# A change to a kernel

A Trainium2 kernel in raw Bass. Each change is traced through the code before it is run; then its result is given, and at the end why.

## The inputs

The reference program's inputs, by name, type and shape:

~~~text
x: float32 [16, 128, 128]
cond_64: float32 [16, 64]
mask_BxS_bf1: bool [16, 128]
L0_cond_wt: float32 [8, 128]
L0_cond_wg: float32 [8, 64]
L0_cond_w_gate: float32 [8, 128, 64]
L0_cond_w_up: float32 [8, 128, 64]
L0_cond_w_down: float32 [8, 64, 128]
L0_cond_sw_gate: float32 [128, 128]
L0_cond_sw_up: float32 [128, 128]
L0_cond_sw_down: float32 [128, 128]
L1_cond_g_norm: float32 [128]
L1_cond_Wq: float32 [128, 1024]
L1_cond_Wkv: float32 [128, 128]
L1_cond_q_scale: float32 [64]
L1_cond_k_scale: float32 [64]
L1_cond_null_attn_bias: float32 [16]
L1_cond_w0: float32 [1, 128]
L1_cond_b0: float32 [128]
L1_cond_g0: float32 [128]
L1_cond_w1: float32 [128, 128]
L1_cond_b1: float32 [128]
L1_cond_g1: float32 [128]
L1_cond_w2: float32 [128, 16]
L1_cond_b2: float32 [16]
L1_cond_Wout: float32 [1024, 128]
L1_cond_g_out: float32 [128]
~~~

## The kernel

This version passes the check below. Parts that the changes do not touch are left out, as marked.

~~~python
from contextlib import ExitStack
import numpy as np
import concourse.bass as bass
from concourse import mybir
F32 = mybir.dt.float32
BF16 = mybir.dt.bfloat16
F16 = mybir.dt.float16
U8 = mybir.dt.uint8
ALU = mybir.AluOpType
ACT = mybir.ActivationFunctionType
AX = mybir.AxisListType
B, T, H = 16, 128, 128
E, M = 8, 64
NH, D = 16, 64
EC = E * M // 128
MC = EC + 1
GB = 4
NG = B // GB
GT = GB * T
HG = 4
HGS = NH // HG
PAIRS = NH // 2
LN_EPS = 1e-5
NEG = -1e30
NORM_MIN = 1e-12
NORM_SCALE = 256.0
SLOPE = 0.01
REL = 2 * T - 1
C_IDENT, C_RANK, C_POS = 0, 128, 128 + B * E
C_FLIP, C_NSEL = C_POS + 1, C_POS + 129
CONST = C_NSEL + PAIRS * NH
C_FIRST, C_LAST = slice(0, C_FLIP), slice(C_FLIP, CONST)
ROWS = 6 * H + 2 * NH + 3 * D
def head_view(ap, g):
    v = ap.rearrange("p (G i r) -> p G r i", G=NH // 8, r=2)
    return v[:, g // 2, g % 2, :]
def build(nc, a, out):
    ctx = ExitStack()
    with ctx:
        def sb(name, shape, dt=F32):
            return ctx.enter_context(nc.sbuf_tensor(name, shape, dt))
        def psum(name, shape, dt=F32):
            return ctx.enter_context(nc.psum_tensor(name, shape, dt))
        def sem(name):
            return ctx.enter_context(nc.semaphore(name))
# ... lines 46 to 120 left out
        qT = sb("qT", [128, PAIRS, T])
# ... lines 122 to 144 left out
        scratch = nc.dram_tensor("relbias_scratch", (NH, REL), F32, kind="Internal").ap()
# ... lines 146 to 159 left out
        m_gs = sem("m_gs")
        t_s, t_pT, t_av, t_q, t_kv, t_qT, t_kT, t_oT, t_anT, t_out = (sem(n) for n in (
            "t_s", "t_pT", "t_av", "t_q", "t_kv", "t_qT", "t_kT", "t_oT", "t_anT", "t_out"))
        c_exp, c_pT, c_q2, c_kv, c_kk, c_kT, c_qT, c_oT, c_anT, c_lnq, c_lno, c_out = (sem(n) for n in (
            "c_exp", "c_pT", "c_q2", "c_kv", "c_kk", "c_kT", "c_qT", "c_oT", "c_anT", "c_lnq", "c_lno", "c_out"))
        e_s, e_mx, e_nm, e_pl, e_dn, e_on, e_sq, e_ss, e_nq, e_qh, e_nl, e_st, e_var, e_no, e_mr = (
            sem(n) for n in ("e_s", "e_mx", "e_nm", "e_pl", "e_dn", "e_on", "e_sq", "e_ss", "e_nq", "e_qh", "e_nl",
                             "e_st", "e_var", "e_no", "e_mr"))
        settled = sem("settled")
        g_xn, g_bias, g_v, g_o = (sem(n) for n in ("g_xn", "g_bias", "g_v", "g_o"))
        block = ctx.enter_context(nc.Block())
        def settle(engine):
            engine.sem_inc(settled, 1)
        def live(m):
            return not isinstance(m, int) or 0 <= m < B
        def later(m):
            return not isinstance(m, int) or m > 0
        @block.sync
        def _(sp):
            def load(dst, src, s):
                sp.dma_start(dst, src).then_inc(s, 16)
# ... lines 181 to 216 left out
            def store(m):
                sp.wait_ge(g_o, 2 * m + 2)
                sp.dma_start(out[bass.ds(m, 1)].rearrange("o t h -> (o t) h"), ores[:]).then_inc(d_out, 16)
            with sp.Fori(0, B) as m:
                store(m)
            sp.wait_ge(d_out, 16 * B)
        L_ROUTE, L_POS, L_MOE, L_ATT = 16 * 3, 16 * 4, 16 * 7, 16 * 10
        GATE, UP = (bk[1], bk[2], bk[1], bk[2], bk[0]), (bk[3], bk[4], bk[3], bk[4], bq[:, 1, :])
        CB, Y = bk[5], bq[:, 0, :]
        @block.tensor
        def _(pe):
# ... lines 228 to 232 left out
            def logits(g):
                pe.wait_ge(one["a_xT"], g + 1)
                for b in range(g * GB, (g + 1) * GB):
                    last = mm(bk[5][:, b * E:(b + 1) * E], xT[:, b * T:(b + 1) * T], wtT[:], start=False,
                              stop=(b == B - 1), skip_group_check=True)
                if g == NG - 1:
                    last.then_inc(one["p_lg"], 1)
            pe.wait_ge(one["v_wt"], 3)
            mm(bk[0][0:B, 64:64 + E], condT[:], wgT[:], start=True, stop=True).then_inc(one["p_gl"], 1)
            for g in range(NG):
# ... lines 243 to 246 left out
                if g == 0:
                    pe.wait_ge(one["v_gld"], 1)
                    pe.wait_ge(one["v_ones"], 1)
                    mm(bk[5][:, 0:B * E], ones[0:B, :], gl[:].rearrange("p b e -> p (b e)"), start=True, stop=False,
                       skip_group_check=True)
                else:
                    logits(g - 1)
            logits(NG - 1)
# ... lines 255 to 259 left out
            def gate_up(q, c):
                x_q = xT[:, bass.ds(q * GT, GT)]
                first = isinstance(q, int) and q == 0
                if c in (2, 3):
                    read = MC * q + c - 1
                elif not first:
                    read = MC * q if c == EC else MC * q - 2 + c
                if c in (2, 3) or not first:
                    pe.wait_ge(m_lk, read)
                mm(GATE[c][:], wg[:, c, :], x_q, start=True, stop=True).then_inc(m_gate, 1)
                if c in (2, 3) or not first:
                    pe.wait_ge(m_hu, read)
                mm(UP[c][:], wu[:, c, :], x_q, start=True, stop=True).then_inc(m_up, 1)
            def coefficients(q, c):
                if c > 0 or not isinstance(q, int) or q > 0:
                    pe.wait_ge(m_h, EC * q + c)
                settle(pe)
                mm(CB[:], esel[:, c, :], cT[:, bass.ds(q * GT, GT)], start=True, stop=True).then_inc(m_cb, 1)
            def down(q, c):
                if c < EC:
                    pe.wait_ge(m_h, EC * q + c + 1)
                else:
                    pe.wait_ge(m_hu, MC * q + MC)
                if c == 0:
                    if not isinstance(q, int) or q > 0:
                        pe.wait_ge(m_x1, q)
                    mm(Y, zrow[:, 0:128], zrow[:], start=True, stop=False, skip_group_check=True)
# ... lines 287 to 311 left out
                    pe.wait_ge(one["a_fro"], 1)
                    mm(bq[:, 1, 0:1], ones[:], fro[:, 1:2], start=True, stop=True).then_inc(one["p_fro"], 1)
                if c == 4:
                    pe.wait_ge(one["v_relT"], 2)
                    pe.wait_ge(one["v_fro"], 1)
                gate_up(0, c)
                if c < EC:
                    coefficients(0, c)
                down(0, c - 2)
            with pe.Fori(1, NG) as q:
                for c in range(MC):
                    gate_up(q, c)
                    if c < EC:
                        coefficients(q, c)
                    if c >= 2:
                        down(q, c - 2)
                    else:
                        down(q - 1, c + 3)
            down(NG - 1, 3)
            down(NG - 1, 4)
            SB, PTB, OB, MB, XB = (bk[0], bk[1]), bk[2], bk[3], bk[4], bk[5]
            def scores(m, g):
                if not live(m):
                    return
                pe.wait_ge(c_qT, 2 * m + 1 + g // 2)
                pe.wait_ge(c_kT, m + 1)
                if later(m) or g >= 2:
                    pe.wait_ge(e_s, 4 * m + g - 1)
                half = slice(D * (g % 2), D * (g % 2) + D)
                for i in range(HG):
                    last = mm(SB[g % 2][:, i * T:(i + 1) * T], qT[half, HG * (g // 2) + i, :], kT[half, :],
                              start=True, stop=True)
                last.then_inc(t_s, 1)
            def probs_T(m, g):
                if not live(m):
                    return
                pe.wait_ge(c_exp, 4 * m + g + 1)
                if later(m) or g >= 1:
                    pe.wait_ge(e_pl, 4 * m + g)
                for i in range(HG):
                    last = tr(PTB[:, i * T:(i + 1) * T], pr[:, g % 2, i, :], ident)
                last.then_inc(t_pT, 1)
            def values(m, g):
                if not live(m):
                    return
                pe.wait_ge(e_pl, 4 * m + g + 1)
                pe.wait_ge(g_v, 2 * m + 2)
                if later(m) or g >= 1:
                    pe.wait_ge(e_on, 4 * m + g)
                for i in range(HG):
                    o = OB[:, i * (D + 1):(i + 1) * (D + 1)]
                    mm(o, pTh[:, g % 2, i, :], vaug[:, 0, :], start=True, stop=False)
                    mm(o, pTh[:, g % 2, i, :], vaug[:, 1, :], start=False, stop=False)
                    last = mm(o, pTl[:, g % 2, i, :], vaug[:, 0, :], start=False, stop=True)
                last.then_inc(t_av, 1)
            def queries(m, half):
                if not live(m):
                    return
                pe.wait_ge(g_xn, m + 1)
                if later(m):
                    pe.wait_ge(c_qT, 2 * m - 1 + half)
                mm(bq[:, half, :], xnb[:], wq[:, half * 512:(half + 1) * 512], start=True, stop=True).then_inc(t_q, 1)
            def keys_values(m):
                if not live(m):
                    return
                pe.wait_ge(g_xn, m + 1)
                if later(m):
                    pe.wait_ge(c_kT, m)
                mm(MB[:, 0:NH + 2 * D], xnb[:], wkvn[:], start=True, stop=True).then_inc(t_kv, 1)
            def queries_T(m, half):
                if not live(m):
                    return
                pe.wait_ge(e_qh, 2 * m + half + 1)
                for c in range(4):
                    cc = 4 * half + c
                    last = tr(bq[:, half, c * T:(c + 1) * T], qh[:, 2 * cc:2 * cc + 2, :].rearrange("p h d -> p (h d)"),
                              ident)
                last.then_inc(t_qT, 1)
            def keys_T(m):
                if not live(m):
                    return
                pe.wait_ge(c_kk, m + 1)
                if not isinstance(m, int) or m > 1:
                    pe.wait_ge(c_anT, m - 1)
                tr(MB[:, 0:T], kk[:].rearrange("p r d -> p (r d)"), ident).then_inc(t_kT, 1)
            def outputs_T(m, half):
                if not live(m):
                    return
                pe.wait_ge(e_on, 4 * m + 2 * half + 2)
                if half == 1:
                    pe.wait_ge(c_oT, 2 * m + 1)
                elif later(m):
                    pe.wait_ge(c_out, m)
                for c in range(4 * half, 4 * half + 4):
                    last = tr(XB[:, (c % 4) * T:(c % 4 + 1) * T], on[:, 2 * c:2 * c + 2, :].rearrange("p h d -> p (h d)"),
                              ident)
                last.then_inc(t_oT, 1)
            def null_weights_T(m):
                if not live(m):
                    return
                pe.wait_ge(e_on, 4 * m + 4)
                if live(m + 2):
                    pe.wait_ge(c_kv, m + 3)
                else:
                    pe.wait_ge(c_kT, B)
                tr(MB[0:NH, 256:256 + T], an[:], ident).then_inc(t_anT, 1)
            def project(m):
                if not live(m):
                    return
                pe.wait_ge(c_oT, 2 * m + 2)
                pe.wait_ge(c_anT, m + 1)
                for c in range(PAIRS):
                    mm(XB[:, 0:H], oT[:, c, :], wo[:, c, :], start=(c == 0), stop=False)
                mm(XB[:, 0:H], anT[:], nvw[:], start=False, stop=True).then_inc(t_out, 1)
            def step(n):
                p, x = n - 1, n + 1
                outputs_T(p, 0)
                queries(x, 0)
                probs_T(n, 0)
                values(p, 3)
                queries(x, 1)
                scores(n, 3)
                keys_values(x)
                outputs_T(p, 1)
                null_weights_T(p)
                probs_T(n, 1)
                values(n, 0)
                project(p)
                queries_T(x, 0)
                keys_T(x)
                probs_T(n, 2)
                values(n, 1)
                scores(x, 0)
                queries_T(x, 1)
                scores(x, 1)
                values(n, 2)
                probs_T(n, 3)
                scores(x, 2)
            def normalised_T(g, bank):
                pe.wait_ge(m_xn, g + 2)
                for i in range(GB):
                    last = tr(bank[:, i * T:(i + 1) * T], xc[:, g * GB + i, :], ident)
                last.then_inc(one["p_xnT"], 1)
            def biases(g):
                if g >= 2:
                    pe.wait_ge(one["a_bias"], g - 1)
                mm((bk[0], bk[5])[g % 2][:], flip, biasr[:, g * HG:(g + 1) * HG, :].rearrange("p i t -> p (i t)"),
                   start=True, stop=True).then_inc(one["p_bias"], 1)
            pe.wait_ge(m_lk, MC * NG)
            pe.wait_ge(m_hu, MC * NG)
            for g in range(NG - 1):
                normalised_T(g, bk[1 + g])
            pe.wait_ge(d_bias, 16 * HGS)
            biases(0)
            pe.wait_ge(m_h, EC * NG)
            biases(1)
            pe.wait_ge(m_x1, NG)
            pe.wait_ge(one["v_wkvn"], 1)
            queries(0, 0)
            queries(0, 1)
            keys_values(0)
            biases(2)
            biases(3)
            pe.wait_ge(one["a_xnT"], 1)
            pe.wait_ge(one["g_nvblk"], 1)
            pe.wait_ge(one["a_wo"], 2)
            for c in range(PAIRS):
                last = mm(SB[1][0:NH, 0:H], nvblk[:, c, :], wo[:, c, :], start=(c == 0), stop=(c == PAIRS - 1))
            last.then_inc(one["p_nvw"], 1)
            keys_T(0)
            queries_T(0, 0)
            queries_T(0, 1)
            pe.wait_ge(one["a_bias"], HGS)
            scores(0, 0)
            pe.wait_ge(one["a_xnT"], NG - 1)
            pe.wait_ge(one["v_nvw"], 1)
            scores(0, 1)
            normalised_T(NG - 1, XB)
            scores(0, 2)
            pe.wait_ge(one["a_xnT"], NG)
            step(0)
            step(1)
            with pe.Fori(2, B - 1) as n:
                step(n)
            step(B - 1)
            step(B)
        @block.scalar
        def _(act):
            fn = nc.scalar.activation
            nc.scalar.preload_act_table_set("natural_log_exp_and_others")
            def rsqrt_seed(dst, tmp, src, s, base):
                fn(tmp, src, ACT.Ln).then_inc(s, 1)
                act.wait_ge(s, base + 1)
                fn(dst, tmp, ACT.Exp, scale=-0.5).then_inc(s, 1)
            def x_T(g):
                act.wait_ge(one["p_xT"], g + 1)
                fn(xT[:, g * GT:(g + 1) * GT], bk[1 + g][:], ACT.Copy).then_inc(one["a_xT"], 1)
            def deviation(k):
                act.wait_ge(one["v_lnp"], k)
                rsqrt_seed(pstat[:, 11:12], pstat[:, 10:11], pstat[:, 8:9], one["a_r1"], 2 * k - 2)
            def silu(k):
                act.wait_ge(one["v_hg"], k)
                fn(ph[:, 2, :], ph[:, 1, :], ACT.Exp, scale=-1.0).then_inc(one["a_e1"], 1)
# ... lines 515 to 524 left out
            def gate(q, c):
                act.wait_ge(m_gate, MC * q + c + 1)
                if not isinstance(q, int):
                    act.wait_ge(m_hu, MC * q - MC + c + 1)
                fn(gs[:, c, :], GATE[c][:], ACT.Copy, scale=SLOPE).then_inc(m_gs, 1)
# ... lines 530 to 536 left out
            gate(0, 3)
            act.wait_ge(one["v_fro"], 1)
            rsqrt_seed(fro[:, 4:5], fro[:, 3:4], fro[:, 2:3], one["a_fro"], 1)
            gate(0, 4)
            act.wait_ge(one["v_nk"], 1)
            rsqrt_seed(nulls[:, 2:3], nulls[:, 1:2], nulls[:, 0:1], one["a_nk"], 0)
            fn(wkvn[:, NH + D:], wkvn[:, NH + D:], ACT.Copy, scale=fro[:, 4:5]).then_inc(one["a_wo"], 1)
            act.wait_ge(one["v_fror"], 1)
            wo_all = wo[:].rearrange("p c n -> p (c n)")
            fn(wo_all, wo_all, ACT.Copy, scale=fro[:, 5:6]).then_inc(one["a_wo"], 1)
            def token_deviation(r):
                act.wait_ge(m_vr, 2 * r + 2)
                rsqrt_seed(rstd[:, 2, :], rstd[:, 1, :], rstd[:, 0, :], m_sd, 2 * r)
            with act.Fori(1, NG) as q:
                for c in range(MC):
                    gate(q, c)
                token_deviation(q - 1)
            PTB, OB, MB, XB = bk[2], bk[3], bk[4], bk[5]
            def exps(m, g):
                if not live(m):
                    return
                act.wait_ge(e_nm, 4 * m + g + 1)
                if later(m) or g >= 2:
                    act.wait_ge(t_pT, 4 * m + g - 1)
                if later(m):
                    act.wait_ge(e_on, 4 * m - 3 + g)
                hs = slice(HG * g, HG * g + HG)
                fn(pn[:, hs], pnd[:, hs], ACT.Exp)
                for i in range(HG):
                    last = fn(pr[:, g % 2, i, :], ssb[:, g % 2, i, :], ACT.Exp, bias=nm[:, HG * g + i:HG * g + i + 1])
                last.then_inc(c_exp, 1)
            def probs_T(m, g):
                if not live(m):
                    return
                act.wait_ge(t_pT, 4 * m + g + 1)
                if later(m) or g >= 2:
                    act.wait_ge(t_av, 4 * m + g - 1)
                fn(pTh[:, g % 2].rearrange("p i t -> p (i t)"), PTB[:], ACT.Copy).then_inc(c_pT, 1)
            def squared_queries(m, half):
                if not live(m):
                    return
                act.wait_ge(t_q, 2 * m + half + 1)
                if later(m):
                    act.wait_ge(e_sq, 3 * m - 2 + half)
                fn(q2[:, 8 * half:8 * half + 8].rearrange("p h d -> p (h d)"), bq[:, half, :],
                   ACT.Square).then_inc(c_q2, 1)
            def keys_values(m):
                if not live(m):
                    return
                act.wait_ge(t_kv, m + 1)
                if later(m):
                    act.wait_ge(g_v, 2 * m)
                    act.wait_ge(e_nl, 2 * m - 1)
                fn(kvs[:], MB[:, 0:NH + 2 * D], ACT.Copy).then_inc(c_kv, 1)
            def outputs_T(m, half):
                if not live(m):
                    return
                act.wait_ge(t_oT, 2 * m + half + 1)
                if later(m):
                    act.wait_ge(t_out, m)
                fn(oT[:, 4 * half:4 * half + 4, :].rearrange("p c t -> p (c t)"), XB[:], ACT.Copy).then_inc(c_oT, 1)
            def null_weights_T(m):
                if not live(m):
                    return
                act.wait_ge(t_anT, m + 1)
                if later(m):
                    act.wait_ge(t_out, m)
                fn(anT[:], MB[0:NH, 256:256 + T], ACT.Copy).then_inc(c_anT, 1)
            def norm_seeds(m):
                if not live(m):
                    return
                act.wait_ge(e_ss, m + 1)
                if later(m):
                    act.wait_ge(e_nq, 3 * m)
                rsqrt_seed(nw[:, 0, :], lns[:], ss[:], c_lnq, 2 * m)
            def unit_keys(m):
                if not live(m):
                    return
                act.wait_ge(e_nq, 3 * m + 3)
                if later(m):
                    act.wait_ge(t_kT, m)
                fn(kk[:], kvs[:, NH:NH + D].rearrange("p (o d) -> p o d", o=1).to_broadcast([128, 2, D]),
                   ACT.Copy, scale=nw[:, 2, NH:NH + 1]).then_inc(c_kk, 1)
            def keys_T(m):
                if not live(m):
                    return
                act.wait_ge(t_kT, m + 1)
                if later(m):
                    act.wait_ge(t_s, 4 * m)
                fn(kT[:], MB[:, 0:T], ACT.Copy, scale=ksc8[:, 0:1]).then_inc(c_kT, 1)
            def queries_T(m, half):
                if not live(m):
                    return
                act.wait_ge(t_qT, 2 * m + half + 1)
                if later(m):
                    act.wait_ge(t_s, 4 * m - 2 + 2 * half)
                fn(qT[:, 4 * half:4 * half + 4, :].rearrange("p c t -> p (c t)"), bq[:, half, :],
                   ACT.Copy).then_inc(c_qT, 1)
            def output_seed(m):
                if not live(m):
                    return
                act.wait_ge(e_var, m + 1)
                rsqrt_seed(onw[:, 2:3], onw[:, 1:2], onw[:, 0:1], c_lno, 2 * m)
            def output(m):
                if not live(m):
                    return
                act.wait_ge(e_mr, m + 1)
                if later(m):
                    act.wait_ge(g_o, 2 * m - 1)
                fn(olin[:], XB[:, 0:H], ACT.Identity, scale=onw[:, 4:5], bias=nmr[:, 0:1]).then_inc(c_out, 1)
            def step(n):
                p, x = n - 1, n + 1
                probs_T(p, 3)
                exps(n, 0)
                outputs_T(p, 0)
                squared_queries(x, 0)
                probs_T(n, 0)
                exps(n, 1)
                squared_queries(x, 1)
                keys_values(x)
                outputs_T(p, 1)
                null_weights_T(p)
                norm_seeds(x)
                probs_T(n, 1)
                exps(n, 2)
                unit_keys(x)
                queries_T(x, 0)
                keys_T(x)
                probs_T(n, 2)
                output_seed(p)
                exps(n, 3)
                output(p)
                queries_T(x, 1)
            def normalised_T(g, bank):
                act.wait_ge(one["p_xnT"], g + 1)
                fn(xT[:, g * GT:(g + 1) * GT], bank[:], ACT.Copy, scale=gnorm[:, 0:1]).then_inc(one["a_xnT"], 1)
            def biases(g):
                act.wait_ge(one["p_bias"], g + 1)
                fn(bias[:, g * HG:(g + 1) * HG, :].rearrange("p i t -> p (i t)"), (bk[0], bk[5])[g % 2][:],
                   ACT.Copy).then_inc(one["a_bias"], 1)
            for g in range(NG - 1):
                normalised_T(g, bk[1 + g])
            biases(0)
            biases(1)
            squared_queries(0, 0)
            squared_queries(0, 1)
            keys_values(0)
            token_deviation(NG - 1)
            biases(2)
            norm_seeds(0)
            biases(3)
            unit_keys(0)
            keys_T(0)
            queries_T(0, 0)
            queries_T(0, 1)
            normalised_T(NG - 1, XB)
            step(0)
            step(1)
            with act.Fori(2, B - 1) as n:
                step(n)
            step(B - 1)
            step(B)
        @block.vector
        def _(dve):
            v = nc.vector
            done = [0]
            def link(*instrs):
                for ins in instrs:
                    ins.then_inc(v_set, 1)
                done[0] += len(instrs)
                dve.wait_ge(v_set, done[0])
            def newton(dst, y, x, t):
                link(v.tensor_tensor(t, y, y, ALU.mult))
                link(v.scalar_tensor_tensor(out=t, in0=t, scalar=-0.5, in1=x, op0=ALU.mult, op1=ALU.mult))
                link(v.scalar_tensor_tensor(out=dst, in0=t, scalar=1.5, in1=y, op0=ALU.add, op1=ALU.mult))
            v.memset(ones[:], 1.0).then_inc(one["v_ones"], 1)
            v.memset(zrow[:], 0.0)
            v.memset(vaug[:, 0, D:D + 1], 1.0)
# ... lines 715 to 743 left out
            def by_batch(ap):
                return ap.rearrange("p (b o) -> p b o", o=1).to_broadcast([128, B, E])
# ... lines 746 to 792 left out
            def later_group(q):
                return not isinstance(q, int) or q > 0
            def leaky(q, c):
                dve.wait_ge(m_gs, MC * q + c + 1)
                v.tensor_tensor(gs[:, c, :], gs[:, c, :], GATE[c][:], ALU.max).then_inc(m_lk, 1)
            def weighted(q, c):
                dve.wait_ge(m_hu, MC * q + c + 1)
                dve.wait_ge(m_cb, EC * q + c + 1)
                if later_group(q):
                    dve.wait_ge(m_d, MC * q - MC + c + 1)
                v.tensor_tensor(hh[:, c, :], hub[:, c % 2, :], CB[:], ALU.mult).then_inc(m_h, 1)
            def gated(q, c):
                dve.wait_ge(m_up, MC * q + c + 1)
                dve.wait_ge(m_lk, MC * q + c + 1)
                if c == EC and later_group(q):
                    dve.wait_ge(m_d, MC * q)
                dst = hub[:, c % 2, :] if c < EC else hh[:, c, :]
                v.tensor_tensor(dst, gs[:, c, :], UP[c][:], ALU.mult).then_inc(m_hu, 1)
            def groups_tokens(r):
                return xa[:, bass.ds(r * GB, GB), :], xc[:, bass.ds(r * GB, GB), :]
            def residual(r):
                x_r, _ = groups_tokens(r)
                dve.wait_ge(m_d, MC * r + MC)
                v.tensor_tensor(x_r, x_r, Y.rearrange("p (b h) -> p b h", b=GB), ALU.add).then_inc(m_x1, 1)
                dve.wait_ge(m_x1, r + 1)
                settle(dve)
                v.tensor_reduce(msum[:], x_r, AX.X, ALU.add).then_inc(m_st, 1)
            def centre(r):
                x_r, xc_r = groups_tokens(r)
                dve.wait_ge(m_st, 3 * r + 1)
                v.tensor_scalar(nmean[:], msum[:], 1.0 / H, None, ALU.mult).then_inc(m_st, 1)
                dve.wait_ge(m_st, 3 * r + 2)
                v.tensor_tensor(xc_r, x_r, nmean[:].rearrange("p (b o) -> p b o", o=1).to_broadcast([128, GB, H]),
                                ALU.subtract).then_inc(m_st, 1)
            def variance(r):
                dve.wait_ge(m_sq, r + 1)
                settle(dve)
                v.tensor_reduce(var[:], sq[:], AX.X, ALU.add).then_inc(m_vr, 1)
                dve.wait_ge(m_vr, 2 * r + 1)
                v.tensor_scalar(rstd[:, 0, :], var[:], 1.0 / H, LN_EPS, ALU.mult, ALU.add).then_inc(m_vr, 1)
            def deviation(r):
                dve.wait_ge(m_sd, 2 * r + 2)
                v.tensor_tensor(rstd[:, 1, :], rstd[:, 2, :], rstd[:, 2, :], ALU.mult).then_inc(m_nt, 1)
                dve.wait_ge(m_nt, 3 * r + 1)
                v.scalar_tensor_tensor(out=rstd[:, 1, :], in0=rstd[:, 1, :], scalar=-0.5, in1=rstd[:, 0, :],
                                       op0=ALU.mult, op1=ALU.mult).then_inc(m_nt, 1)
                dve.wait_ge(m_nt, 3 * r + 2)
                dve.wait_ge(m_xn, r + 1)
                v.scalar_tensor_tensor(out=rstd[:, 3, :], in0=rstd[:, 1, :], scalar=1.5, in1=rstd[:, 2, :],
                                       op0=ALU.add, op1=ALU.mult).then_inc(m_nt, 1)
# ... lines 843 to 869 left out
            SCALE = 8.0 * NORM_SCALE * NORM_SCALE
# ... lines 871 to 893 left out
                        centre(q - 1)
                    if c == 3:
                        variance(q - 1)
                    if c == 4:
                        deviation(q - 1)
            SB, PTB, OB, XB = (bk[0], bk[1]), bk[2], bk[3], bk[5]
            def biased_scores(m, g):
                if not live(m):
                    return
                dve.wait_ge(t_s, 4 * m + g + 1)
                dve.wait_ge(g_bias, 4 * m + g + 1)
                if later(m) or g >= 2:
                    dve.wait_ge(c_exp, 4 * m + g - 1)
                settle(dve)
                for i in range(HG):
                    h = HG * g + i
                    last = v.tensor_tensor_reduce(ssb[:, g % 2, i, :], SB[g % 2][:, i * T:(i + 1) * T],
                                                  biasm[:, h, :], 1.0, -3e38, ALU.add, ALU.max, mx[:, h:h + 1])
                last.then_inc(e_s, 1)
            def maxima(m, g):
                if not live(m):
                    return
                hs = slice(HG * g, HG * g + HG)
                dve.wait_ge(e_s, 4 * m + g + 1)
                dve.wait_ge(e_nl, 2 * m + 2)
                v.scalar_tensor_tensor(out=nm[:, hs], in0=mx[:, hs], scalar=-1.0, in1=nnl[:, 0, hs],
                                       op0=ALU.mult, op1=ALU.min).then_inc(e_mx, 1)
            def null_shifts(m, g):
                if not live(m):
                    return
                hs = slice(HG * g, HG * g + HG)
                dve.wait_ge(e_mx, 4 * m + g + 1)
                v.tensor_tensor(pnd[:, hs], nm[:, hs], nnl[:, 0, hs], ALU.subtract).then_inc(e_nm, 1)
            def low_part(m, g):
                if not live(m):
                    return
                dve.wait_ge(c_pT, 4 * m + g + 1)
                if later(m) or g >= 2:
                    dve.wait_ge(t_av, 4 * m + g - 1)
                v.tensor_tensor(pTl[:, g % 2].rearrange("p i t -> p (i t)"), PTB[:],
                                pTh[:, g % 2].rearrange("p i t -> p (i t)"), ALU.subtract).then_inc(e_pl, 1)
            o_g = OB[:, 0:HG * (D + 1)].rearrange("p (i d) -> p i d", d=D + 1)
            def sums(m, g):
                if not live(m):
                    return
                dve.wait_ge(t_av, 4 * m + g + 1)
                v.tensor_tensor(den[:, 0, :], o_g[:, :, D], pn[:, HG * g:HG * g + HG], ALU.add).then_inc(e_dn, 1)
            def inverse_sums(m, g):
                if not live(m):
                    return
                dve.wait_ge(e_dn, 8 * m + 2 * g + 1)
                v.reciprocal(den[:, 1, :], den[:, 0, :]).then_inc(e_dn, 1)
            def attention(m, g):
                if not live(m):
                    return
                dve.wait_ge(e_dn, 8 * m + 2 * g + 2)
                if later(m):
                    dve.wait_ge(t_oT, 2 * m - 1 + g // 2)
                    dve.wait_ge(t_anT, m)
                v.tensor_tensor(head_view(an[:], g), pn[:, HG * g:HG * g + HG], den[:, 1, :], ALU.mult)
                on_g = on[:].rearrange("p (G i r) d -> p G r i d", G=2, r=2)[:, g // 2, g % 2]
                v.tensor_tensor(on_g, o_g[:, :, 0:D],
                                den[:, 1, :].rearrange("p (i o) -> p i o", o=1).to_broadcast([128, HG, D]),
                                ALU.mult).then_inc(e_on, 1)
            def query_norms(m, half):
                if not live(m):
                    return
                dve.wait_ge(c_q2, 2 * m + half + 1)
                if later(m):
                    dve.wait_ge(c_lnq, 2 * m - 1)
                v.tensor_reduce(ss[:, 8 * half:8 * half + 8], q2[:, 8 * half:8 * half + 8], AX.X,
                                ALU.add).then_inc(e_sq, 1)
            def key_norm(m):
                if not live(m):
                    return
                dve.wait_ge(c_kv, m + 1)
                v.tensor_tensor_reduce(k2[:], kvs[:, NH:NH + D], kvs[:, NH:NH + D], 1.0, 0.0, ALU.mult, ALU.add,
                                       ss[:, NH:NH + 1]).then_inc(e_sq, 1)
            def scaled_norms(m):
                if not live(m):
                    return
                dve.wait_ge(e_sq, 3 * m + 3)
                v.tensor_scalar(ss[:], ss[:], NORM_MIN ** 2, NORM_SCALE ** 2, ALU.max, ALU.mult).then_inc(e_ss, 1)
            def inverse_norms(m, part):
                if not live(m):
                    return
                if part == 0:
                    dve.wait_ge(c_lnq, 2 * m + 2)
                    v.tensor_tensor(nw[:, 1, :], nw[:, 0, :], nw[:, 0, :], ALU.mult).then_inc(e_nq, 1)
                if part == 1:
                    dve.wait_ge(e_nq, 3 * m + 1)
                    v.scalar_tensor_tensor(out=nw[:, 1, :], in0=nw[:, 1, :], scalar=-0.5, in1=ss[:],
                                           op0=ALU.mult, op1=ALU.mult).then_inc(e_nq, 1)
                if part == 2:
                    dve.wait_ge(e_nq, 3 * m + 2)
                    if later(m):
                        dve.wait_ge(c_kk, m)
                    v.scalar_tensor_tensor(out=nw[:, 2, :], in0=nw[:, 1, :], scalar=1.5, in1=nw[:, 0, :],
                                           op0=ALU.add, op1=ALU.mult).then_inc(e_nq, 1)
            def unit_queries(m, half):
                if not live(m):
                    return
                dve.wait_ge(e_nq, 3 * m + 3)
                if later(m):
                    dve.wait_ge(t_qT, 2 * m - 1 + half)
                hs = slice(8 * half, 8 * half + 8)
                v.tensor_tensor(qh[:, hs], bq[:, half, :].rearrange("p (h d) -> p h d", d=D),
                                nw[:, 2, hs].rearrange("p (h o) -> p h o", o=1).to_broadcast([128, 8, D]),
                                ALU.mult).then_inc(e_qh, 1)
            def null_logits(m):
                if not live(m):
                    return
                dve.wait_ge(e_nq, 3 * m + 3)
                dve.wait_ge(c_kv, m + 1)
                v.scalar_tensor_tensor(out=nnl[:, 1, :], in0=kvs[:, 0:NH], scalar=-1.0, in1=nw[:, 2, 0:NH],
                                       op0=ALU.mult, op1=ALU.mult).then_inc(e_nl, 1)
            def biased_null_logits(m):
                if not live(m):
                    return
                dve.wait_ge(e_nl, 2 * m + 1)
                order = "p (G i r) -> p G r i"
                for G in range(2):
                    last = v.tensor_tensor(nnl[:, 0, :].rearrange("p (G r i) -> p G r i", G=2, r=2)[:, G],
                                           nnl[:, 1, :].rearrange(order, G=2, r=2)[:, G],
                                           nullb.rearrange(order, G=2, r=2)[:, G], ALU.subtract)
                last.then_inc(e_nl, 1)
            def output_sums(m):
                if not live(m):
                    return
                dve.wait_ge(t_out, m + 1)
                v.bn_stats(ost[:], XB[:, 0:H]).then_inc(e_st, 1)
            def output_variance(m):
                if not live(m):
                    return
                dve.wait_ge(e_st, 2 * m + 1)
                if later(m):
                    dve.wait_ge(e_mr, m)
                settle(dve)
                v.bn_aggr(omv[:], ost[:]).then_inc(e_st, 1)
            def step(n):
                p, x = n - 1, n + 1
                sums(p, 3)
                query_norms(x, 0)
                inverse_sums(p, 3)
                maxima(n, 2)
                attention(p, 3)
                low_part(n, 0)
                query_norms(x, 1)
                key_norm(x)
                null_shifts(n, 2)
                scaled_norms(x)
                biased_scores(n, 3)
                inverse_norms(x, 0)
                sums(n, 0)
                inverse_norms(x, 1)
                inverse_sums(n, 0)
                inverse_norms(x, 2)
                maxima(n, 3)
                unit_queries(x, 0)
                low_part(n, 1)
                attention(n, 0)
                output_sums(p)
                null_logits(x)
                null_shifts(n, 3)
                output_variance(p)
                unit_queries(x, 1)
                sums(n, 1)
                low_part(n, 2)
                inverse_sums(n, 1)
                biased_null_logits(x)
                attention(n, 1)
                biased_scores(x, 0)
                sums(n, 2)
                maxima(x, 0)
                inverse_sums(n, 2)
                null_shifts(x, 0)
                biased_scores(x, 1)
                low_part(n, 3)
                maxima(x, 1)
                attention(n, 2)
                null_shifts(x, 1)
                biased_scores(x, 2)
# ... lines 1076 to 1112 left out
        def _(pool):
# ... lines 1114 to 1126 left out
            def squares(r):
                pool.wait_ge(m_st, 3 * r + 3)
                xc_r = xc[:, bass.ds(r * GB, GB), :]
                settle(pool)
                g_.tensor_tensor(sq[:], xc_r, xc_r, ALU.mult).then_inc(m_sq, 1)
# ... lines 1132 to 1138 left out
            def tokens(m):
                if not live(m):
                    return
                if later(m):
                    pool.wait_ge(t_kv, m)
                settle(pool)
                g_.tensor_copy(xnb[:], xT[:, bass.ds(m * T, T)]).then_inc(g_xn, 1)
            def masked_bias(m, g):
                if not live(m):
                    return
                if later(m):
                    pool.wait_ge(e_s, 4 * m - 3 + g)
                hs = slice(HG * g, HG * g + HG)
                settle(pool)
                g_.tensor_tensor(biasm[:, hs, :], bias[:, hs, :], maskb[:, bass.ds(m, 1), :].to_broadcast([128, HG, T]),
                                 ALU.add).then_inc(g_bias, 1)
            def batch_values(m):
                if not live(m):
                    return
                pool.wait_ge(c_kv, m + 1)
                if later(m):
                    pool.wait_ge(t_av, 4 * m)
                settle(pool)
                g_.tensor_copy(vaug[:, 0, 0:D], kvs[:, NH + D:NH + 2 * D]).then_inc(g_v, 1)
                pool.wait_ge(g_v, 2 * m + 1)
                g_.tensor_tensor(vaug[:, 1, 0:D], kvs[:, NH + D:NH + 2 * D], vaug[:, 0, 0:D],
                                 ALU.subtract).then_inc(g_v, 1)
            def output(m):
                if not live(m):
# ... lines 1168 to 1183 left out
                settle(pool)
                g_.tensor_scalar(nmr[:], omv[:, 0:1], onw[:, 4:5], -1.0, ALU.mult, ALU.mult).then_inc(e_mr, 1)
                pool.wait_ge(c_out, m + 1)
                g_.tensor_tensor(osc[:], olin[:], gout, ALU.mult).then_inc(g_o, 1)
                pool.wait_ge(g_o, 2 * m + 1)
                if later(m):
                    pool.wait_ge(d_out, 16 * m)
                settle(pool)
                g_.tensor_tensor(ores[:], osc[:], xa[:, bass.ds(m, 1), :].rearrange("p o h -> p (o h)"),
                                 ALU.add).then_inc(g_o, 1)
            def step(n):
                p, x = n - 1, n + 1
                tokens(x)
                masked_bias(n, 3)
                batch_values(n)
                masked_bias(x, 0)
                masked_bias(x, 1)
                masked_bias(x, 2)
                output(p)
# ... lines 1203 to 1217 left out
_INS = ["x", "cond_64", "mask_BxS_bf1", "L0_cond_w_gate", "L0_cond_w_up", "L0_cond_w_down", "L0_cond_sw_gate",
        "L0_cond_sw_up", "L0_cond_sw_down", "L1_cond_g_norm", "L1_cond_Wq", "L1_cond_Wkv", "L1_cond_q_scale",
        "L1_cond_k_scale", "L1_cond_w1", "L1_cond_w2", "L1_cond_Wout"]
def shape_constants():
# ... lines 1222 to 1229 left out
    rank = np.tile(np.arange(E, 0, -1, dtype=np.float32), (128, B))
# ... lines 1231 to 1235 left out
def packed(inputs):
    names = ("L1_cond_w0", "L1_cond_b0", "L1_cond_g0", "L1_cond_b1", "L1_cond_g1", "L1_cond_g_out", "L1_cond_b2",
             "L1_cond_null_attn_bias")
    vectors = [inputs[n].reshape(-1) for n in names]
    vectors += [inputs["cond_64"][0], inputs["L1_cond_q_scale"], inputs["L1_cond_k_scale"]]
    return {
        "p_rows": np.concatenate(vectors).reshape(1, ROWS),
        "p_router": np.concatenate([inputs["L0_cond_wt"], inputs["L0_cond_wg"]], axis=1),
    }
def kernel(**inputs):
# ... lines 1246 to 1252 left out
    for name, v in named:
# ... lines 1254 to 1256 left out
        aps[name] = nc.dram_tensor(f"in_{name}", v.shape, _mybir.dt.from_np(v.dtype), kind="ExternalInput").ap()
    aps["mask"] = aps["mask_BxS_bf1"]
    out = nc.dram_tensor("out_0", (B, T, H), F32, kind="ExternalOutput").ap()
# ... lines 1260 to 1263 left out
~~~

## The check

Each version is built for the chip and then run in the instruction-level simulator with its race detector on. The run must end, and the outputs must be finite and agree with the reference within bounds. A version can fail by a data race, a semaphore race, a deadlock, NaN or inf, wrong values, a read of memory that it has not written, or a refusal by the build. The simulator fills memory that was never written with NaN and refuses most reads of bytes that still belong to an earlier tile.

## Change 1, to the kernel above

~~~diff
--- before.py
+++ after.py
@@ -333,8 +333,10 @@
             def scores(m, g):
                 if not live(m):
                     return
-                pe.wait_ge(c_qT, 2 * m + 1 + g // 2)
-                pe.wait_ge(c_kT, m + 1)
+                if g < 2:
+                    pe.wait_ge(c_kT, m + 1)
+                else:
+                    pe.wait_ge(c_qT, 2 * m + 2)
                 if later(m) or g >= 2:
                     pe.wait_ge(e_s, 4 * m + g - 1)
                 half = slice(D * (g % 2), D * (g % 2) + D)
@@ -355,7 +357,8 @@
                 if not live(m):
                     return
                 pe.wait_ge(e_pl, 4 * m + g + 1)
-                pe.wait_ge(g_v, 2 * m + 2)
+                if g == 0:
+                    pe.wait_ge(g_v, 2 * m + 2)
                 if later(m) or g >= 1:
                     pe.wait_ge(e_on, 4 * m + g)
                 for i in range(HG):
@@ -367,16 +370,12 @@
             def queries(m, half):
                 if not live(m):
                     return
-                pe.wait_ge(g_xn, m + 1)
-                if later(m):
-                    pe.wait_ge(c_qT, 2 * m - 1 + half)
+                if half == 0:
+                    pe.wait_ge(g_xn, m + 1)
                 mm(bq[:, half, :], xnb[:], wq[:, half * 512:(half + 1) * 512], start=True, stop=True).then_inc(t_q, 1)
             def keys_values(m):
                 if not live(m):
                     return
-                pe.wait_ge(g_xn, m + 1)
-                if later(m):
-                    pe.wait_ge(c_kT, m)
                 mm(MB[:, 0:NH + 2 * D], xnb[:], wkvn[:], start=True, stop=True).then_inc(t_kv, 1)
             def queries_T(m, half):
                 if not live(m):
@@ -391,8 +390,6 @@
                 if not live(m):
                     return
                 pe.wait_ge(c_kk, m + 1)
-                if not isinstance(m, int) or m > 1:
-                    pe.wait_ge(c_anT, m - 1)
                 tr(MB[:, 0:T], kk[:].rearrange("p r d -> p (r d)"), ident).then_inc(t_kT, 1)
             def outputs_T(m, half):
                 if not live(m):
@@ -409,7 +406,6 @@
             def null_weights_T(m):
                 if not live(m):
                     return
-                pe.wait_ge(e_on, 4 * m + 4)
                 if live(m + 2):
                     pe.wait_ge(c_kv, m + 3)
                 else:
@@ -478,8 +474,8 @@
             for c in range(PAIRS):
                 last = mm(SB[1][0:NH, 0:H], nvblk[:, c, :], wo[:, c, :], start=(c == 0), stop=(c == PAIRS - 1))
             last.then_inc(one["p_nvw"], 1)
+            queries_T(0, 0)
             keys_T(0)
-            queries_T(0, 0)
             queries_T(0, 1)
             pe.wait_ge(one["a_bias"], HGS)
             scores(0, 0)
@@ -558,8 +554,6 @@
                 act.wait_ge(e_nm, 4 * m + g + 1)
                 if later(m) or g >= 2:
                     act.wait_ge(t_pT, 4 * m + g - 1)
-                if later(m):
-                    act.wait_ge(e_on, 4 * m - 3 + g)
                 hs = slice(HG * g, HG * g + HG)
                 fn(pn[:, hs], pnd[:, hs], ACT.Exp)
                 for i in range(HG):
@@ -569,15 +563,11 @@
                 if not live(m):
                     return
                 act.wait_ge(t_pT, 4 * m + g + 1)
-                if later(m) or g >= 2:
-                    act.wait_ge(t_av, 4 * m + g - 1)
                 fn(pTh[:, g % 2].rearrange("p i t -> p (i t)"), PTB[:], ACT.Copy).then_inc(c_pT, 1)
             def squared_queries(m, half):
                 if not live(m):
                     return
                 act.wait_ge(t_q, 2 * m + half + 1)
-                if later(m):
-                    act.wait_ge(e_sq, 3 * m - 2 + half)
                 fn(q2[:, 8 * half:8 * half + 8].rearrange("p h d -> p (h d)"), bq[:, half, :],
                    ACT.Square).then_inc(c_q2, 1)
             def keys_values(m):
@@ -586,50 +576,37 @@
                 act.wait_ge(t_kv, m + 1)
                 if later(m):
                     act.wait_ge(g_v, 2 * m)
-                    act.wait_ge(e_nl, 2 * m - 1)
                 fn(kvs[:], MB[:, 0:NH + 2 * D], ACT.Copy).then_inc(c_kv, 1)
             def outputs_T(m, half):
                 if not live(m):
                     return
                 act.wait_ge(t_oT, 2 * m + half + 1)
-                if later(m):
-                    act.wait_ge(t_out, m)
                 fn(oT[:, 4 * half:4 * half + 4, :].rearrange("p c t -> p (c t)"), XB[:], ACT.Copy).then_inc(c_oT, 1)
             def null_weights_T(m):
                 if not live(m):
                     return
                 act.wait_ge(t_anT, m + 1)
-                if later(m):
-                    act.wait_ge(t_out, m)
                 fn(anT[:], MB[0:NH, 256:256 + T], ACT.Copy).then_inc(c_anT, 1)
             def norm_seeds(m):
                 if not live(m):
                     return
                 act.wait_ge(e_ss, m + 1)
-                if later(m):
-                    act.wait_ge(e_nq, 3 * m)
                 rsqrt_seed(nw[:, 0, :], lns[:], ss[:], c_lnq, 2 * m)
             def unit_keys(m):
                 if not live(m):
                     return
                 act.wait_ge(e_nq, 3 * m + 3)
-                if later(m):
-                    act.wait_ge(t_kT, m)
                 fn(kk[:], kvs[:, NH:NH + D].rearrange("p (o d) -> p o d", o=1).to_broadcast([128, 2, D]),
                    ACT.Copy, scale=nw[:, 2, NH:NH + 1]).then_inc(c_kk, 1)
             def keys_T(m):
                 if not live(m):
                     return
                 act.wait_ge(t_kT, m + 1)
-                if later(m):
-                    act.wait_ge(t_s, 4 * m)
                 fn(kT[:], MB[:, 0:T], ACT.Copy, scale=ksc8[:, 0:1]).then_inc(c_kT, 1)
             def queries_T(m, half):
                 if not live(m):
                     return
                 act.wait_ge(t_qT, 2 * m + half + 1)
-                if later(m):
-                    act.wait_ge(t_s, 4 * m - 2 + 2 * half)
                 fn(qT[:, 4 * half:4 * half + 4, :].rearrange("p c t -> p (c t)"), bq[:, half, :],
                    ACT.Copy).then_inc(c_qT, 1)
             def output_seed(m):
@@ -641,8 +618,6 @@
                 if not live(m):
                     return
                 act.wait_ge(e_mr, m + 1)
-                if later(m):
-                    act.wait_ge(g_o, 2 * m - 1)
                 fn(olin[:], XB[:, 0:H], ACT.Identity, scale=onw[:, 4:5], bias=nmr[:, 0:1]).then_inc(c_out, 1)
             def step(n):
                 p, x = n - 1, n + 1
@@ -686,8 +661,8 @@
             norm_seeds(0)
             biases(3)
             unit_keys(0)
+            queries_T(0, 0)
             keys_T(0)
-            queries_T(0, 0)
             queries_T(0, 1)
             normalised_T(NG - 1, XB)
             step(0)
@@ -915,7 +890,8 @@
                     return
                 hs = slice(HG * g, HG * g + HG)
                 dve.wait_ge(e_s, 4 * m + g + 1)
-                dve.wait_ge(e_nl, 2 * m + 2)
+                if g == 0:
+                    dve.wait_ge(e_nl, 2 * m + 2)
                 v.scalar_tensor_tensor(out=nm[:, hs], in0=mx[:, hs], scalar=-1.0, in1=nnl[:, 0, hs],
                                        op0=ALU.mult, op1=ALU.min).then_inc(e_mx, 1)
             def null_shifts(m, g):
@@ -928,8 +904,6 @@
                 if not live(m):
                     return
                 dve.wait_ge(c_pT, 4 * m + g + 1)
-                if later(m) or g >= 2:
-                    dve.wait_ge(t_av, 4 * m + g - 1)
                 v.tensor_tensor(pTl[:, g % 2].rearrange("p i t -> p (i t)"), PTB[:],
                                 pTh[:, g % 2].rearrange("p i t -> p (i t)"), ALU.subtract).then_inc(e_pl, 1)
             o_g = OB[:, 0:HG * (D + 1)].rearrange("p (i d) -> p i d", d=D + 1)
@@ -947,9 +921,6 @@
                 if not live(m):
                     return
                 dve.wait_ge(e_dn, 8 * m + 2 * g + 2)
-                if later(m):
-                    dve.wait_ge(t_oT, 2 * m - 1 + g // 2)
-                    dve.wait_ge(t_anT, m)
                 v.tensor_tensor(head_view(an[:], g), pn[:, HG * g:HG * g + HG], den[:, 1, :], ALU.mult)
                 on_g = on[:].rearrange("p (G i r) d -> p G r i d", G=2, r=2)[:, g // 2, g % 2]
                 v.tensor_tensor(on_g, o_g[:, :, 0:D],
@@ -959,8 +930,6 @@
                 if not live(m):
                     return
                 dve.wait_ge(c_q2, 2 * m + half + 1)
-                if later(m):
-                    dve.wait_ge(c_lnq, 2 * m - 1)
                 v.tensor_reduce(ss[:, 8 * half:8 * half + 8], q2[:, 8 * half:8 * half + 8], AX.X,
                                 ALU.add).then_inc(e_sq, 1)
             def key_norm(m):
@@ -986,16 +955,13 @@
                                            op0=ALU.mult, op1=ALU.mult).then_inc(e_nq, 1)
                 if part == 2:
                     dve.wait_ge(e_nq, 3 * m + 2)
-                    if later(m):
-                        dve.wait_ge(c_kk, m)
                     v.scalar_tensor_tensor(out=nw[:, 2, :], in0=nw[:, 1, :], scalar=1.5, in1=nw[:, 0, :],
                                            op0=ALU.add, op1=ALU.mult).then_inc(e_nq, 1)
             def unit_queries(m, half):
                 if not live(m):
                     return
-                dve.wait_ge(e_nq, 3 * m + 3)
-                if later(m):
-                    dve.wait_ge(t_qT, 2 * m - 1 + half)
+                if half == 0:
+                    dve.wait_ge(e_nq, 3 * m + 3)
                 hs = slice(8 * half, 8 * half + 8)
                 v.tensor_tensor(qh[:, hs], bq[:, half, :].rearrange("p (h d) -> p h d", d=D),
                                 nw[:, 2, hs].rearrange("p (h o) -> p h o", o=1).to_broadcast([128, 8, D]),
@@ -1003,8 +969,6 @@
             def null_logits(m):
                 if not live(m):
                     return
-                dve.wait_ge(e_nq, 3 * m + 3)
-                dve.wait_ge(c_kv, m + 1)
                 v.scalar_tensor_tensor(out=nnl[:, 1, :], in0=kvs[:, 0:NH], scalar=-1.0, in1=nw[:, 2, 0:NH],
                                        op0=ALU.mult, op1=ALU.mult).then_inc(e_nl, 1)
             def biased_null_logits(m):
@@ -1026,8 +990,6 @@
                 if not live(m):
                     return
                 dve.wait_ge(e_st, 2 * m + 1)
-                if later(m):
-                    dve.wait_ge(e_mr, m)
                 settle(dve)
                 v.bn_aggr(omv[:], ost[:]).then_inc(e_st, 1)
             def step(n):
~~~

### Trace

1. Hunks in order.
- PE `scores`: groups 0-1 wait only `c_kT`, groups 2-3 only `c_qT` at 2m+2 (qT, kT).
- PE `values`: `g_v` only at g 0 (vaug).
- PE `queries`, `keys_values`: `c_qT`, `c_kT` and most `g_xn` waits go (bq, MB, xnb).
- PE `keys_T` loses `c_anT`; `null_weights_T` loses `e_on` (MB, an).
- PE and ACT prologue: `queries_T(0, 0)` moves ahead of `keys_T(0)`.
- ACT: reuse waits go from exps (pn), probs_T (pTh), squared_queries (q2), keys_values (kvs), outputs_T (oT), null_weights_T (anT), norm_seeds (nw), unit_keys (kk), keys_T (kT), queries_T (qT), output (olin).
- DVE: maxima (`e_nl` only at g 0), low_part (pTl), attention (on, an), query_norms (ss), inverse_norms (nw row 2), unit_queries (qh), null_logits (all waits), output_variance (omv).

2. `scores(x, 0)` reads the first half of qT, yet waits only `c_kT` at x+1. Does that cover `c_qT` 2x+1? The ACT step runs `unit_keys(x)`, `queries_T(x, 0)`, `keys_T(x)`. The Trainium skill's PSUM page calls ScalarE's queue strict FIFO, so the `c_kT` increment follows the qT copy. The prologue swap gives m=0 the same order. `scores(x, 2)` waits `c_qT` 2x+2 and comes after `scores(x, 0)` on PE, so it has kT as well. Covered.

3. Can the prologue swap lock up? PE `queries_T(0, 0)` waits `e_qh` 1, from DVE `unit_queries(0, 0)`, which needs `e_nq` 3; that needs `c_lnq` 2 from ACT `norm_seeds(0)`, ahead of the swap. PE then reaches `keys_T(0)`, waiting `c_kk` 1 from `unit_keys(0)`, also ahead on ACT. ACT waits `t_qT` 1, then `t_kT` 1, in the order PE makes them. No printed edge closes a cycle. The DVE prologue is partly left out.

4. PE bank reuse. `queries(x, 0)` in step n overwrites bq half 0, last copied by ACT `queries_T(n, 0)`. Step n-1 ran `scores(n, 0)`, whose `c_kT` n+1 covers that copy. Half 1 needs `c_qT` 2n+2, which `scores(n, 2)` waited for at the end of step n-1. For x=1 the prologue's `scores(0, 0)` and `scores(0, 2)` do it, with values 1 and 2. `g_xn` at half 0 precedes `queries(x, 1)` and `keys_values(x)` on PE.

5. Bank MB. `keys_values(x)` must follow ACT `keys_T(n)`: `scores(n, 0)` has `c_kT` n+1. It shares the bank with the null weights; `project(p-1)` in step n-1 waited `c_anT` p, so ACT's read at columns 256-383 is over. `keys_T(x)` needed `c_anT` x-1 = n; `project(p)`, just before it in the step, waits p+1 = n. For x=2 that is `project(0)` with value 1. `null_weights_T(p)` follows `outputs_T(p, 1)`, whose wait is 4p+4, the same number. At p=15 in step(16) that neighbour is live and still waits 64.

6. `values`: `values(n, 0)` waits `g_v` 2n+2; n,1 and n,2 follow in the step and n,3 in the next. No later vaug is written before `t_av` 4m in `batch_values`. Closed.

7. ACT overwriting PE's operands. PE matmuls start and complete in program order per the Trainium skill's TensorE page, so a later PE increment covers earlier reads.
- qT and kT: `t_qT` 2x+1 comes from PE `queries_T(x, 0)`, after `scores(n, 3)`; `t_kT` and the half 1 transpose come later still.
- pTh: is `values(m, g-2)` before `probs_T(m, g)` on PE? Pairs: values(p,2) in step n-1 before probs_T(n,0); values(p,3) before probs_T(n,1); values(n,0) before probs_T(n,2); values(n,1) before probs_T(n,3). All four hold.
- pTl: DVE takes `c_pT` from ACT, which took `t_pT`; the same pairs apply.
- oT and anT: `project(p-1)` is in step n-1, ahead of `outputs_T(p, 0)`.
- kk: ACT's own `keys_T(n)` already waited `t_kT` n+1.

8. ACT overwriting DVE's operands. `exps(n, g)` writes pn after `e_nm` 4n+g+1; `attention(p, g)` must precede `null_shifts(n, g)` on DVE. g=0: attention(p,0) is earlier in step p. g=1: attention(p,1) precedes null_shifts(n,1) there. g=2: attention(p,2) is in step p, null_shifts(n,2) in step n. g=3: attention(p,3) precedes null_shifts(n,3) in step n. VectorE is strict FIFO too, so the increment covers them.
q2: ACT's `norm_seeds(n)` waited `e_ss` n+1, after both `query_norms(n, *)`. kvs: `exps(n, 0)` precedes `keys_values(x)` on ACT, and its `e_nm` passes through `maxima(n, 0)` with `e_nl` 2n+2, beyond the removed 2n+1; pool keeps `g_v`. nw row 0: `unit_keys(n)` waited `e_nq` 3n+3.

9. olin: ACT `output(p)` waits `e_mr` p+1. Pool makes that increment after `pool.wait_ge(g_o, 2 * m + 1)` for m = p-1, which is the completed read of olin. The lines between are left out but lie inside the same sequence.

10. DVE reuse. `attention(n, 0)` follows `sums(n, 0)` with `t_av` 4n+1, from PE `values(n, 0)`, after both `outputs_T(p, *)` and `null_weights_T(p)`; on and an are free. ss: `inverse_norms(n, 0)` waited `c_lnq` 2n+2. nw row 2: `inverse_norms(x, 0)` waits `c_lnq` 2x+2, and ACT's `norm_seeds(x)` follows `unit_keys(n)`. qh: `query_norms(x, 0)` depends on `t_q` 2x+1, after PE's `queries_T(n, 1)`. omv: `e_mr` p, then ACT `c_out` p, PE `outputs_T(p, 0)`, `project(p)`, `t_out` p+1, `output_sums(p)`; the chain reaches `output_variance(p)`.

11. Same-engine reads on DVE need a real wait or an explicit drain, as the per-op DRAIN does not make them safe (the Trainium skill's VectorE page). `null_logits(x)` reads nw row 2: `unit_queries(x, 0)` ahead of it in `step` waits `e_nq` 3x+3, and `key_norm(x)` waited `c_kv` x+1. `maxima` g 1-3 read nnl after g 0's wait. For m=0 the DVE prologue order is left out, so `null_logits(0)` after `unit_queries(0, 0)` cannot be confirmed.

12. Semaphores: no increment was altered; each counter whose waits changed is raised by one engine, in the same sequence as before, apart from the consistent PE/ACT swap on separate counters. No semaphore race appears.

13. Each removed wait is implied by another on the printed lines. The riskiest access is `null_logits` reading nw row 2 with no wait; `dve.wait_ge(e_nq, 3 * m + 3)` in `unit_queries` half 0 closes it in every step, with the unprinted prologue as the residue. The forecast is a pass.

Verdict before the run: it passes the check (chance of passing: 90 in 100).

### Result

The version passed the check.

## Why change 1 passed

A near version failed with a data race:

~~~text
RaceCondition: Single-core race (core 0)
WRITE(qT) without proper synchronization with prior op READ(qT) which is PE instruction #236, but this WRITE is only synchronized with PE instructions through #231.
Prior Instruction I-404 :  PE Matmult wait:S[c_kT]>=1 out=[dt.float32@bk0_set:[[512, 128], [1, 128]]] in=[dt.float32@kT_set:[[128, 64], [1, 128]], dt.float32@qT_set:[[1024, 64], [1, 128]]] start_tensor_calc=True stop_tensor_calc=True tile_size=(64, 128) tile_position=(0, 0) 
Current Instruction I-1164 : ACT Activation wait:S[t_qT]>=1 out=[dt.float32@qT_set:[[1024, 128], [1, 512]]] in=[dt.float32@bq_set:[[1024, 128], [1, 512]], 0, 1, 0] func=ActivationFunctionType.Copy  update:S[c_qT]++1
~~~

From that version to this one:

~~~diff
--- before.py
+++ after.py
@@ -475,6 +475,6 @@
                 last = mm(SB[1][0:NH, 0:H], nvblk[:, c, :], wo[:, c, :], start=(c == 0), stop=(c == PAIRS - 1))
             last.then_inc(one["p_nvw"], 1)
+            queries_T(0, 0)
             keys_T(0)
-            queries_T(0, 0)
             queries_T(0, 1)
             pe.wait_ge(one["a_bias"], HGS)
@@ -662,6 +662,6 @@
             biases(3)
             unit_keys(0)
+            queries_T(0, 0)
             keys_T(0)
-            queries_T(0, 0)
             queries_T(0, 1)
             normalised_T(NG - 1, XB)
~~~

The easiest break is `scores(m, 0)` and `scores(m, 1)`. They read the first half of `qT`, but for that half and for `kT` they wait only `pe.wait_ge(c_kT, m + 1)`. This is enough only where ACT copies that half of `qT` before `kT`: the Trainium skill's PSUM page calls ScalarE's queue strict FIFO, and engine-attached increments fire on completion. In `step`, ACT's `queries_T(x, 0)` already stands before `keys_T(x)`. The prologue has to be swapped to match for m = 0.

The near version has the new `scores` but the old prologue order. There `c_kT` reaches 1 before the `qT` copy. The message names the pair: I-404, a PE matmul with `wait:S[c_kT]>=1` reading `qT`, and I-1164, the ACT copy into `qT` with `wait:S[t_qT]>=1`, so `queries_T(0, 0)`. That copy is ordered with PE only through #231, and the read is #236. I-404 is likely the first matmul of `scores(0, 0)`.

In this version `queries_T(0, 0)` comes before `keys_T(0)` on ACT, so `c_kT` >= 1 implies the copy. PE makes the same swap, so `t_qT` and `t_kT` are produced in the order ACT waits for them. The passing kernel had the old order too; `pe.wait_ge(c_qT, 2 * m + 1 + g // 2)` protected it.

On a chip. No chip run of this version is shown, and a pass in the simulator leaves that open.

The trace in hindsight. The forecast was right. Step 2 decided it: it found the missing `c_qT` wait, the FIFO order on ACT, and the swap as the cover for m = 0.

Step 2's "waits only `c_kT` at x+1" is false, as is "wait only `c_kT`" in step 1: for m > 0 `scores` also waits `e_s` at 4m + g - 1, and groups 2-3 keep it for every m. In step 5, "`project(p)`, just before it in the step" is false: `queries_T(x, 0)` stands between it and `keys_T(x)`. The cover by `c_anT` still holds.

Steps 3, 9 and 11 rested partly on left-out lines. The pass settles, for the simulator, the prologue deadlock and `null_logits(0)`.

To carry over. When a wait on one counter is dropped because a later counter of the same in-order engine implies it, check that the producer issues the two in that order everywhere, the prologue for m = 0 as well as the loop step.
